# Extra tensor-engine matmuls between the lead-in score units at the start of the attention block

A Trainium2 kernel in raw Bass, reviewed for correctness before it was run.

## The reference

~~~python
import numpy as np
import jax
import jax.numpy as jnp
def _softmax(x, axis=-1):
    return jax.nn.softmax(x, axis=axis)
def _gelu(x):
    return jax.nn.gelu(x, approximate=True)
def _silu(x):
    return jax.nn.silu(x)
def _sigmoid(x):
    return jax.nn.sigmoid(x)
def _layernorm(x, axis=-1, eps=1e-05):
    m = jnp.mean(x, axis=axis, keepdims=True)
    v = jnp.var(x, axis=axis, keepdims=True)
    return (x - m) / jnp.sqrt(v + eps)
def _scatter_add(tgt, idx, src, axis=0):
    return tgt.at[idx].add(src)
def _segment_sum(src, seg, n):
    return jax.ops.segment_sum(src, seg, n)
kernel_name = 'mk_seq_postln_d1_jaxref_r4_d491ce'
def setup_inputs(seed: int=0):
    np.random.seed(seed)
    _w = jnp.asarray
    def _L0_attn_setup():
        import jax, jax.numpy as jnp
        import numpy as np
        from math import sqrt
        D, H, B, L = (256, 16, 2, 512)
        DK = D // H
        def linear(x, w, b):
            return x @ w.T + b
        def conv1d(x, w, b, padding, groups=1):
            y = jax.lax.conv_general_dilated(x, w, window_strides=(1,), padding=(padding,), dimension_numbers=('NCH', 'OIH', 'NCH'), feature_group_count=groups)
            return y + b[None, :, None]
        key = jax.random.key(seed)
        ks = jax.random.split(key, 26)
        def n(k, shape, s=0.02):
            return jax.random.normal(k, shape, jnp.float32) * s
        return {'x': jax.random.normal(ks[0], (B, L, D), jnp.float32), 'Wq_w': n(ks[1], (D, D)), 'Wq_b': n(ks[2], (D,)), 'Wk_w': n(ks[3], (D, D)), 'Wk_b': n(ks[4], (D,)), 'Wv_w': n(ks[5], (D, D)), 'Wv_b': n(ks[6], (D,)), 'convq_w': n(ks[7], (D, D, 3)), 'convq_b': n(ks[8], (D,)), 'convk_w': n(ks[9], (D, D, 3)), 'convk_b': n(ks[10], (D,)), 'qproj_w': n(ks[11], (D, 2 * D)), 'qproj_b': n(ks[12], (D,)), 'kproj_w': n(ks[13], (D, 2 * D)), 'kproj_b': n(ks[14], (D,)), 'tau1_w': n(ks[15], (2 * D, 1, 3)), 'tau1_b': n(ks[16], (2 * D,)), 'tau2_w': n(ks[17], (H, 2 * D, 1)), 'tau2_b': n(ks[18], (H,)), 'del1_w': n(ks[19], (2 * D, 1, 3)), 'del1_b': n(ks[20], (2 * D,)), 'del2_w': n(ks[21], (H, 2 * D, 1)), 'del2_b': n(ks[22], (H,)), 'out_w': n(ks[23], (D, D)), 'out_b': n(ks[24], (D,))}
    _L0_attn_in = _L0_attn_setup()
    def _L0_ffn_setup():
        import jax, jax.numpy as jnp
        import numpy as np
        BLOCK = 32
        BETA = 4.0
        RANGE_SCALE = 0.5
        FP4_MAX = 6.0
        TINY = 1e-30
        def _fp4_round(a):
            e = jnp.clip(jnp.floor(jnp.log2(jnp.maximum(a, TINY))), 0.0, 2.0)
            step = jnp.exp2(e - 1.0)
            return jnp.round(a / step) * step
        def mxfp4_pseudo_quant(x, delta, block_size=BLOCK, beta=BETA, range_scale=RANGE_SCALE):
            shp = x.shape
            xb = x.reshape(-1, block_size)
            amax = jnp.max(jnp.abs(xb), axis=-1, keepdims=True)
            e = jnp.floor(jnp.log2(jnp.maximum(amax, TINY)))
            scale = jnp.where(amax > 0, jnp.exp2(e - 2.0), 1.0)
            d = range_scale * jnp.tanh(beta * delta)
            scale = scale * jnp.exp2(d)
            xs = xb / scale
            q = jnp.sign(xs) * _fp4_round(jnp.clip(jnp.abs(xs), 0.0, FP4_MAX))
            y = scale * (xs + jax.lax.stop_gradient(q - xs))
            return y.reshape(shp)
        key = jax.random.key(seed)
        ks = jax.random.split(key, 5)
        B, S, D_IN, D_OUT = (4, 2048, 256, 256)
        x = jax.random.normal(ks[0], (B, S, D_IN), dtype=jnp.float32)
        weight = jax.random.normal(ks[1], (D_OUT, D_IN), dtype=jnp.float32) * 0.02
        bias = jax.random.normal(ks[2], (D_OUT,), dtype=jnp.float32) * 0.02
        delta_w = jax.random.normal(ks[3], (D_OUT, D_IN // BLOCK), dtype=jnp.float32) * 0.01
        delta_act = jax.random.normal(ks[4], (1,), dtype=jnp.float32) * 0.01
        return {'x': x, 'weight': weight, 'bias': bias, 'delta_w': delta_w, 'delta_act': delta_act}
    _L0_ffn_in = _L0_ffn_setup()
    _d = {'L0_attn_x': _L0_attn_in['x'], 'L0_attn_Wq_w': _L0_attn_in['Wq_w'], 'L0_attn_Wq_b': _L0_attn_in['Wq_b'], 'L0_attn_Wk_w': _L0_attn_in['Wk_w'], 'L0_attn_Wk_b': _L0_attn_in['Wk_b'], 'L0_attn_Wv_w': _L0_attn_in['Wv_w'], 'L0_attn_Wv_b': _L0_attn_in['Wv_b'], 'L0_attn_convq_w': _L0_attn_in['convq_w'], 'L0_attn_convq_b': _L0_attn_in['convq_b'], 'L0_attn_convk_w': _L0_attn_in['convk_w'], 'L0_attn_convk_b': _L0_attn_in['convk_b'], 'L0_attn_qproj_w': _L0_attn_in['qproj_w'], 'L0_attn_qproj_b': _L0_attn_in['qproj_b'], 'L0_attn_kproj_w': _L0_attn_in['kproj_w'], 'L0_attn_kproj_b': _L0_attn_in['kproj_b'], 'L0_attn_tau1_w': _L0_attn_in['tau1_w'], 'L0_attn_tau1_b': _L0_attn_in['tau1_b'], 'L0_attn_tau2_w': _L0_attn_in['tau2_w'], 'L0_attn_tau2_b': _L0_attn_in['tau2_b'], 'L0_attn_del1_w': _L0_attn_in['del1_w'], 'L0_attn_del1_b': _L0_attn_in['del1_b'], 'L0_attn_del2_w': _L0_attn_in['del2_w'], 'L0_attn_del2_b': _L0_attn_in['del2_b'], 'L0_attn_out_w': _L0_attn_in['out_w'], 'L0_attn_out_b': _L0_attn_in['out_b'], 'L0_ffn_weight': _L0_ffn_in['weight'], 'L0_ffn_bias': _L0_ffn_in['bias'], 'L0_ffn_delta_w': _L0_ffn_in['delta_w'], 'L0_ffn_delta_act': _L0_ffn_in['delta_act']}
    _x0 = _d['L0_attn_x']
    _d['L0_attn_x'] = jax.random.normal(jax.random.fold_in(jax.random.key(seed), 1), (2, 2048, 256), dtype=_x0.dtype)
    del _x0
    return _d
def reference(L0_attn_x, L0_attn_Wq_w, L0_attn_Wq_b, L0_attn_Wk_w, L0_attn_Wk_b, L0_attn_Wv_w, L0_attn_Wv_b, L0_attn_convq_w, L0_attn_convq_b, L0_attn_convk_w, L0_attn_convk_b, L0_attn_qproj_w, L0_attn_qproj_b, L0_attn_kproj_w, L0_attn_kproj_b, L0_attn_tau1_w, L0_attn_tau1_b, L0_attn_tau2_w, L0_attn_tau2_b, L0_attn_del1_w, L0_attn_del1_b, L0_attn_del2_w, L0_attn_del2_b, L0_attn_out_w, L0_attn_out_b, L0_ffn_weight, L0_ffn_bias, L0_ffn_delta_w, L0_ffn_delta_act):
    def _L0_attn_ref(x, Wq_w, Wq_b, Wk_w, Wk_b, Wv_w, Wv_b, convq_w, convq_b, convk_w, convk_b, qproj_w, qproj_b, kproj_w, kproj_b, tau1_w, tau1_b, tau2_w, tau2_b, del1_w, del1_b, del2_w, del2_b, out_w, out_b):
        import jax, jax.numpy as jnp
        import numpy as np
        from math import sqrt
        D, H, B, L = (256, 16, 2, 512)
        DK = D // H
        def linear(x, w, b):
            return x @ w.T + b
        def conv1d(x, w, b, padding, groups=1):
            y = jax.lax.conv_general_dilated(x, w, window_strides=(1,), padding=(padding,), dimension_numbers=('NCH', 'OIH', 'NCH'), feature_group_count=groups)
            return y + b[None, :, None]
        b_, l_, _ = x.shape
        q_in = linear(x, Wq_w, Wq_b).transpose(0, 2, 1)
        Q3 = conv1d(q_in, convq_w, convq_b, (1, 1))
        Q_cat = jnp.concatenate([q_in, Q3], axis=1).transpose(0, 2, 1)
        Q = linear(Q_cat, qproj_w, qproj_b).reshape(b_, l_, H, DK).transpose(0, 2, 1, 3)
        k_in = linear(x, Wk_w, Wk_b).transpose(0, 2, 1)
        K3 = conv1d(k_in, convk_w, convk_b, (1, 1))
        K_cat = jnp.concatenate([k_in, K3], axis=1).transpose(0, 2, 1)
        K = linear(K_cat, kproj_w, kproj_b).reshape(b_, l_, H, DK).transpose(0, 2, 1, 3)
        V = linear(x, Wv_w, Wv_b).reshape(b_, l_, H, DK).transpose(0, 2, 1, 3)
        x_conv = x.transpose(0, 2, 1)
        tau = jax.nn.sigmoid(conv1d(jax.nn.gelu(conv1d(x_conv, tau1_w, tau1_b, (1, 1), groups=D), approximate=False), tau2_w, tau2_b, (0, 0)))
        delta = jax.nn.sigmoid(conv1d(jax.nn.gelu(conv1d(x_conv, del1_w, del1_b, (1, 1), groups=D), approximate=False), del2_w, del2_b, (0, 0)))
        scores = jnp.einsum('bhqd,bhkd->bhqk', Q, K) / sqrt(DK)
        scores = scores * tau[..., None] + delta[:, :, None, :]
        attn = jax.nn.softmax(scores, axis=-1)
        out = jnp.einsum('bhqk,bhkd->bhqd', attn, V)
        out = out.transpose(0, 2, 1, 3).reshape(b_, l_, D)
        return linear(out, out_w, out_b)
    def _L0_ffn_ref(x, weight, bias, delta_w, delta_act):
        import jax, jax.numpy as jnp
        import numpy as np
        BLOCK = 32
        BETA = 4.0
        RANGE_SCALE = 0.5
        FP4_MAX = 6.0
        TINY = 1e-30
        def _fp4_round(a):
            e = jnp.clip(jnp.floor(jnp.log2(jnp.maximum(a, TINY))), 0.0, 2.0)
            step = jnp.exp2(e - 1.0)
            return jnp.round(a / step) * step
        def mxfp4_pseudo_quant(x, delta, block_size=BLOCK, beta=BETA, range_scale=RANGE_SCALE):
            shp = x.shape
            xb = x.reshape(-1, block_size)
            amax = jnp.max(jnp.abs(xb), axis=-1, keepdims=True)
            e = jnp.floor(jnp.log2(jnp.maximum(amax, TINY)))
            scale = jnp.where(amax > 0, jnp.exp2(e - 2.0), 1.0)
            d = range_scale * jnp.tanh(beta * delta)
            scale = scale * jnp.exp2(d)
            xs = xb / scale
            q = jnp.sign(xs) * _fp4_round(jnp.clip(jnp.abs(xs), 0.0, FP4_MAX))
            y = scale * (xs + jax.lax.stop_gradient(q - xs))
            return y.reshape(shp)
        x_q = mxfp4_pseudo_quant(x, delta_act)
        w_q = mxfp4_pseudo_quant(weight, delta_w.reshape(-1, 1))
        return jnp.einsum('bsd,od->bso', x_q, w_q) + bias
    x = L0_attn_x
    x = _layernorm(x + _L0_attn_ref(x, L0_attn_Wq_w, L0_attn_Wq_b, L0_attn_Wk_w, L0_attn_Wk_b, L0_attn_Wv_w, L0_attn_Wv_b, L0_attn_convq_w, L0_attn_convq_b, L0_attn_convk_w, L0_attn_convk_b, L0_attn_qproj_w, L0_attn_qproj_b, L0_attn_kproj_w, L0_attn_kproj_b, L0_attn_tau1_w, L0_attn_tau1_b, L0_attn_tau2_w, L0_attn_tau2_b, L0_attn_del1_w, L0_attn_del1_b, L0_attn_del2_w, L0_attn_del2_b, L0_attn_out_w, L0_attn_out_b), axis=-1)
    x = _layernorm(x + _L0_ffn_ref(x, L0_ffn_weight, L0_ffn_bias, L0_ffn_delta_w, L0_ffn_delta_act), axis=-1)
    return x
_drawn_inputs = setup_inputs
def setup_inputs(seed=0):
    import zlib
    import numpy as np
    out = dict(_drawn_inputs(seed))
    spreads = {}
    factors = {'L0_attn_Wq_w': 8.0,
     'L0_attn_Wq_b': 8.0,
     'L0_attn_Wk_w': 8.0,
     'L0_attn_Wk_b': 64.0,
     'L0_attn_Wv_w': 8.0,
     'L0_attn_Wv_b': 4.495,
     'L0_attn_convq_w': 8.0,
     'L0_attn_convq_b': 8.0,
     'L0_attn_convk_w': 8.0,
     'L0_attn_convk_b': 200.0,
     'L0_attn_qproj_w': 8.0,
     'L0_attn_qproj_b': 8.0,
     'L0_attn_kproj_w': 8.0,
     'L0_attn_kproj_b': 200.0,
     'L0_attn_tau1_w': 25.328,
     'L0_attn_tau1_b': 32.247,
     'L0_attn_tau2_w': 22.442,
     'L0_attn_tau2_b': 63.369,
     'L0_attn_del1_w': 47.131,
     'L0_attn_del1_b': 64.0,
     'L0_attn_del2_w': 46.813,
     'L0_attn_del2_b': 200.0,
     'L0_attn_out_w': 4.512,
     'L0_ffn_bias': 2.919,
     'L0_ffn_delta_w': 3.943,
     'L0_attn_out_b': 5.136}
    for name, (base, spread) in spreads.items():
        noise = np.random.default_rng([zlib.crc32(name.encode()), seed]).standard_normal(out[name].shape)
        drawn = base * np.exp(spread * noise) if base else spread * noise
        out[name] = jnp.asarray(drawn.astype(out[name].dtype))
    for name, factor in factors.items():
        out[name] = (out[name] * factor).astype(out[name].dtype)
    return out
~~~

## The kernel before

This version passed the check below.

Parts that the change does not touch are left out, as marked.

~~~python
from contextlib import ExitStack
import concourse.bass as bass
from concourse import mybir
F32 = mybir.dt.float32
I32 = mybir.dt.int32
F32R = mybir.dt.float32r
BF16 = mybir.dt.bfloat16
ALU = mybir.AluOpType
ACT = mybir.ActivationFunctionType
AX = mybir.AxisListType
P = 128
NB, L, D = 2, 2048, 256
H, DK = 16, 16
CT = D // P
TAPS = 3
LP = L + TAPS - 1
CH = 512
NQ = L // CH
NCHUNK = NB * NQ
TT = CH // P
HG = 4
NG = NB * H // HG
NIT = NG * NQ
KT = L // P
HALF = P // 2
HH = HG // 2
K_PARTS = (0, 0, 1)
Q_PARTS = (0, 1, 0)
TERMS = len(K_PARTS)
ROW_AUG = TERMS * DK
ROW_MAX = ROW_AUG + 2
K_S = ROW_MAX
K_ST = ROW_MAX + 2
VW = DK + 1
ZW = 64
BLOCK = 32
NBLK = D // BLOCK
EPS = 1e-5
TINY = 1e-30
LN2 = 0.6931471805599453
EXPONENT = 0x7F800000
THREE = ((0, 0), (0, 1), (1, 0))
GROUP_DMAS = 2 * (2 * TERMS + 1)
# ... lines 44 to 55 left out
def quantise(nc, link, v, x, n, work, scratch, small, factor):
    p2, sc, rs = small
    blocks = lambda t: t.rearrange("p n (k e) -> p (n k) e", e=BLOCK)
    wide = lambda t: t.unsqueeze(2).broadcast_to([P, n * NBLK, BLOCK])
    link(nc.vector.tensor_reduce(p2, blocks(x), AX.X, ALU.max, apply_absolute_value=True))
    link(nc.vector.tensor_scalar(p2, p2, TINY, None, ALU.max))
    link(nc.vector.tensor_scalar(p2.bitcast(I32), p2.bitcast(I32), EXPONENT, None, ALU.bitwise_and))
# ... lines 63 to 74 left out
def layer_kernel(nc, t, out):
    dram = lambda name, shape, dt: nc.dram_tensor(name, shape, dt, kind="Internal").ap()
# ... lines 77 to 83 left out
    with ExitStack() as top:
        def sb(ctx, name, shape, dt=F32):
            return ctx.enter_context(nc.sbuf_tensor(name, shape, dt))
        def sem(name):
            return top.enter_context(nc.semaphore(name))
        ps = top.enter_context(nc.psum_tensor("ps", [P, 8, CH], F32))
        k_set = sb(top, "k_set", [P, 2, HH, L], F32R)
        q_set = sb(top, "q_set", [P, 2, HH, L], F32R)
        v_all = sb(top, "v_all", [P, NB * KT, H, VW])
        ident_f = sb(top, "ident_f", [P, P])
# ... lines 94 to 99 left out
        def group_load(eng, g, done, cols=slice(0, L)):
            b, h0 = g // (H // HG), g % (H // HG) * HG
            for n in range(GROUP_DMAS):
                half, r = n // (GROUP_DMAS // 2), n % (GROUP_DMAS // 2)
                heads = slice(h0 + HH * half, h0 + HH * (half + 1))
                base = HALF * half
                if r < 2 * TERMS:
                    dst, src, parts = (k_set, k_parts, K_PARTS) if r < TERMS else (q_set, q_parts, Q_PARTS)
                    r %= TERMS
                    eng.dma_start(dst[base + DK * r:base + DK * (r + 1), g % 2, :, cols].bitcast(F32),
                                  src[parts[r], b, heads, :, cols].rearrange("h d l -> d h l")).then_inc(done, 16)
                else:
                    eng.dma_start(k_set[base + ROW_AUG:base + ROW_AUG + 2, g % 2, :, cols].bitcast(F32),
                                  delta_parts[:, b, heads, cols]).then_inc(done, 16)
        loads_of = lambda groups: 16 * GROUP_DMAS * (NQ + groups - 1)
        UNITS = HH * TT * NQ
        LEAD = 12
        DEFER = 3
# ... lines 118 to 126 left out
        PER = UNITS + 1
        SLOTS = 2 * KT
# ... lines 129 to 131 left out
        nm_ready, group_loaded = sem("nm_ready"), sem("group_loaded")
        def rows_of(half, count):
            return slice(HALF * half, HALF * half + count)
        def s_unit(pe, s):
            j, u = items[s]
# ... lines 137 to 141 left out
            qt, jh, kc = u // (HH * NQ), u // NQ % HH, u % NQ
            for half in range(2):
                r = rows_of(half, K_S)
                last = nc.tensor.matmul(ps[:, s_bank(s) + half, :], q_set[r, g % 2, jh, lo + qt * P:lo + (qt + 1) * P],
                                        k_set[r, g % 2, jh, kc * CH:(kc + 1) * CH], start=True, stop=True)
            last.then_inc(s_full, 1)
        def max_unit(dve, s):
# ... lines 149 to 151 left out
            b0 = s_bank(s)
            nc.vector.tensor_reduce(mx[:, j % 2, :, jh, qt, kc], ps[:, b0:b0 + 2, :], AX.X, ALU.max).then_inc(s_free, 1)
        early = top.enter_context(ExitStack())
        x_c = sb(early, "x_c", [P, 2, CT, CH + TAPS - 1])
# ... lines 156 to 176 left out
        W_CONV, W_PROJ = 2 * CT * TAPS * D, 2 * 2 * CT * D
# ... lines 178 to 198 left out
        N_DW = 8
        V_BANK, TD_BANK = 2, 3
        COMBOS = [(k, c, r) for c in range(CT) for r in range(2) for k in range(2)]
        PRE_STEP = {4: (0, 0, 0, 0, 0, 0, 2), 5: (0, 0, 1, 1, 1, 1, 1), 6: (0, 0, 1, 1, 1, 1, 1), 7: (2, 2, 2, 2, 2, 2, 4)}
# ... lines 203 to 218 left out
        with nc.Block() as block:
# ... lines 220 to 268 left out
            def _(pool):
# ... lines 270 to 272 left out
                nc.gpsimd.affine_select(out=ident_f[:], in_=ident_f[:], compare_op=ALU.not_equal, fill=1.0, base=0,
                                        pattern=[[-1, P]], channel_multiplier=1).then_inc(ident_ready, 1)
                for n, ones in enumerate((k_set[:].bitcast(F32), q_set[:].bitcast(F32), v_all[:, :, :, DK:VW])):
                    if n == 2:
                        pool.wait_ge(beta_full, 2)
# ... lines 278 to 280 left out
            def _(act):
# ... lines 282 to 309 left out
                def k_highs(n, o):
# ... lines 311 to 313 left out
                    for which, cols in edges(n):
                        last = nc.scalar.activation(k_sp[:, o, 0, cols], ps[:, o, cols], ACT.Identity, bias=side_bias[:, 1, o, which:which + 1])
                    last.then_inc(k_high, 1)
                act.wait_ge(dw_loaded, 16 * N_DW)
# ... lines 318 to 323 left out
                for n in range(NCHUNK):
                    act.wait_ge(td_full, n + 1)
                    if n > 0:
                        act.wait_ge(tau_stored, 16 * n)
                        act.wait_ge(d_split, n)
                    nc.scalar.activation(td[0:H, :], ps[0:H, TD_BANK, :], ACT.Sigmoid, bias=pw_b[0:H, :])
                    nc.scalar.activation(td[32:32 + H, :], ps[32:32 + H, TD_BANK, :], ACT.Sigmoid, bias=pw_b[32:32 + H, :]).then_inc(td_ready, 1)
                    if n + 1 < NCHUNK:
                        middle(n + 1, range(4))
# ... lines 333 to 351 left out
            def _(dve):
# ... lines 353 to 362 left out
                def k_lows(n, o):
                    dve.wait_ge(k_high, CT * n + o + 1)
                    for which, cols in edges(n):
                        last = nc.vector.scalar_tensor_tensor(k_sp[:, o, 1, cols], ps[:, o, cols], side_bias[:, 1, o, which:which + 1],
                                                              k_sp[:, o, 0, cols].bitcast(F32), ALU.add, ALU.subtract)
                    last.then_inc(k_split, 1)
                def v_bias(n, v):
# ... lines 370 to 372 left out
                    nc.vector.tensor_tensor(
                        v_all[:, n * TT + 2 * v:n * TT + 2 * v + 2, :, 0:DK], ps[:, V_BANK, :].rearrange("p (a h d) -> p a h d", a=2, h=H),
                        bv_bc[:].rearrange("p (h d) -> p h d", h=H).unsqueeze(1).broadcast_to([P, 2, H, DK]), ALU.add).then_inc(v_evac, 1)
                def q_scale(n, o):
# ... lines 377 to 380 left out
                    for which, cols in edges(n):
                        last = nc.vector.scalar_tensor_tensor(qx[:, o, cols], ps[:, o, cols], side_bias[:, 0, o, which:which + 1],
                                                              tau_r[:, o, cols], ALU.add, ALU.mult)
                    last.then_inc(q_evac, 1)
# ... lines 385 to 387 left out
                def m_split(s, order):
                    for t_ in range(TAPS):
                        n = TAPS * order + t_
                        dve.wait_ge(m_full, n + 1)
                        src, parts = ps[:, 3 * order + t_, :].rearrange("p (c o) -> p c o", c=CT), [m_p[:, k, s, :, t_, :] for k in range(2)]
                        if s == 0:
                            high(nc.vector, parts[0], src).then_inc(m_out, 1)
# ... lines 395 to 401 left out
                def side_bias_of(s, order):
                    dve.wait_ge(beta_full, order + 1)
                    beta = ps[:, 6 + order, 0:CT * 3].rearrange("p (g k) -> p g k", k=3)
                    bias = side_bias[:, s]
                    link(nc.vector.tensor_reduce(bias[:, :, 0], beta, AX.X, ALU.add))
# ... lines 407 to 416 left out
                for order, s in enumerate((1, 0)):
                    for t_ in range(TAPS):
                        dve.wait_ge(d_full, TAPS * order + t_ + 1)
                        for c in range(CT):
                            src = ps[:, 3 * order + t_, D * c:D * (c + 1)]
                            if t_ == 1:
                                nc.vector.tensor_tensor(d_t[:, s, c, t_, :], src, proj[:, s, c, :], ALU.add).then_inc(d_out, 1)
# ... lines 424 to 441 left out
                for n in range(NCHUNK):
# ... lines 443 to 474 left out
                    pre_max(n, 6)
            @block.tensor
            def _(pe):
                half = lambda n: ps[:, n // 2, (n % 2) * D:(n % 2 + 1) * D]
                for order, s in enumerate((1, 0)):
                    pe.wait_ge(w_loaded[s], 32)
                    for t_ in range(TAPS):
                        for c in range(CT):
                            for m in range(CT):
                                last = nc.tensor.matmul(half(6 * order + CT * t_ + c), conv[:, s, m, t_, P * c:P * (c + 1)],
                                                        proj[:, s, CT + m, :], start=(m == 0), stop=(m == CT - 1))
                        last.then_inc(d_full, 1)
                pe.wait_ge(w_in_loaded, 16 * 5)
                for order, s in enumerate((1, 0)):
                    pe.wait_ge(d_out, 6 * (order + 1))
                    for t_ in range(TAPS):
                        for i in range(CT):
                            for c in range(CT):
                                last = nc.tensor.matmul(half(6 * order + CT * t_ + i), w_in[:, s, c, P * i:P * (i + 1)],
                                                        d_t[:, s, c, t_, :], start=(c == 0), stop=(c == CT - 1))
                        last.then_inc(m_full, 1)
                def beta(s, order):
                    for o in range(CT):
                        cols = slice(P * o, P * (o + 1))
                        for k in range(TAPS):
# ... lines 500 to 502 left out
                            for n, (w, v) in enumerate(group):
                                last = nc.tensor.matmul(ps[:, 6 + order, o * 3 + k:o * 3 + k + 1], w, v, start=(n == 0), stop=(n == len(group) - 1))
                    last.then_inc(beta_full, 1)
                def project(n, side, o, done):
                    terms = [(c, tap, k) for c in range(CT) for tap in range(TAPS) for k in THREE]
                    for m, (c, tap, (kw, kx_)) in enumerate(terms):
                        last = nc.tensor.matmul(ps[:, o, :], m_p[:, kw, side, c, tap, P * o:P * (o + 1)], x_p[:, n % 2, kx_, c, tap:tap + CH],
                                                start=(m == 0), stop=(m == len(terms) - 1))
                    last.then_inc(done, 1)
                def values(n, v):
                    if 2 * n + v > 0:
                        pe.wait_ge(v_evac, 2 * n + v)
                    for a in range(2):
                        terms = [(c, k) for c in range(CT) for k in THREE]
                        lo = 1 + (2 * v + a) * P
                        for m, (c, (kx_, kw)) in enumerate(terms):
                            last = nc.tensor.matmul(ps[:, V_BANK, D * a:D * (a + 1)], x_p[:, n % 2, kx_, c, lo:lo + P],
                                                    wv_p[:, kw, c, :], start=(m == 0), stop=(m == len(terms) - 1))
                    last.then_inc(v_full, 1)
                def pointwise(n):
                    if n > 0:
                        pe.wait_ge(td_ready, n)
                    for j, (k, c, r) in enumerate(COMBOS):
                        pe.wait_ge(gelu_done, 8 * n + j + 1)
                        last = nc.tensor.matmul(ps[32 * k:32 * k + H, TD_BANK, :], pw_w[:, k, 2 * c + r, :], hid[:, k, c, r, :],
                                                start=(j < 2), stop=(j >= 6))
                    last.then_inc(td_full, 1)
# ... lines 530 to 557 left out
                    project(n, 0, 1, q_full)
                    pre_scores(n, 5)
                    if n + 1 < NCHUNK:
                        pointwise(n + 1)
                    pre_scores(n, 6)
        early.close()
        fw = sb(top, "fw", [P, CT, D])
        fw_p = sb(top, "fw_p", [P, 2, CT, D], F32R)
        wo_t = sb(top, "wo_t", [P, CT, D])
        ident_b = sb(top, "ident_b", [P, P], BF16)
        ones3 = sb(top, "ones3", [P, P], BF16)
        bias3 = sb(top, "bias3", [P, 2, 2, D], BF16)
        bias_in = sb(top, "bias_in", [P, 2, D])
        z = sb(top, "z", [P, NCHUNK, ZW])
        rz = sb(top, "rz", [P, NCHUNK, ZW])
        x_in = sb(top, "x_in", [P, 2, TT, D])
        v_first = v_all[:, 0:KT].rearrange("p k h w -> p (k h w)")
        a_t = [v_first[:, CT * CH * p:CT * CH * (p + 1)].rearrange("p (c q) -> p c q", c=CT) for p in range(2)]
        r_t = [v_first[:, CT * CH * (2 + p):CT * CH * (3 + p)].rearrange("p (c q) -> p c q", c=CT) for p in range(2)]
        z_loaded = [sem(f"z_loaded{k}") for k in range(3)]
        z_stored = [sem(f"z_stored{k}") for k in range(3)]
        z_ready = sem("z_ready")
        a_loaded = [sem(f"a_loaded{p}") for p in range(2)]
        x_in_loaded = [sem(f"x_in_loaded{p}") for p in range(2)]
        a_norm = sem("a_norm")
        A_INC = 16 * (HG + CT)
        Z_SETS = ((0, NQ), (NQ, NCHUNK - 1), (NCHUNK - 1, NCHUNK))
        z_set_of = lambda n: next(k for k, (lo, hi) in enumerate(Z_SETS) if lo <= n < hi)
        def z_load(sp, k):
            for n in range(*Z_SETS[k]):
                sp.dma_start(z[:, n], z_rows[n].rearrange("g h (s e) -> (g h s) e", e=ZW)).then_inc(z_loaded[k], 16)
        def z_reciprocal(dve, k):
            lo, hi = Z_SETS[k]
            dve.wait_ge(z_loaded[k], 16 * (hi - lo))
            nc.vector.reciprocal(rz[:, lo:hi], z[:, lo:hi]).then_inc(z_ready, 1)
        def z_store(sp, k):
            sp.wait_ge(z_ready, k + 1)
            for n in range(*Z_SETS[k]):
                sp.dma_start(rz_rows[n].rearrange("g h (s e) -> (g h s) e", e=ZW), rz[:, n]).then_inc(z_stored[k], 16)
        def chunk_load(sp, n):
            p, k = n % 2, z_set_of(n)
            sp.dma_start(x_in[:, p], t["x"][n * CH:(n + 1) * CH, :].rearrange("(a p) d -> p a d", p=P)).then_inc(x_in_loaded[p], 16)
            for g in range(HG):
                i = n // NQ * (HG * NQ) + g * NQ + n % NQ
                half = slice(64 * (g % 2), 64 * (g % 2) + 64)
                src = att[i].rearrange("(h r) q -> h r q", h=HG)[:, 0:DK, :]
                sp.dma_start(a_t[p][half, g // 2, :], src).then_inc(a_loaded[p], 16)
            sp.wait_ge(z_stored[k], 16 * (Z_SETS[k][1] - Z_SETS[k][0]))
            for c in range(CT):
                src = rz_rows[n, 2 * c:2 * (c + 1)].rearrange("g h q -> (g h) q").unsqueeze(1).broadcast_to([2 * HG, DK, CH])
                sp.dma_start(r_t[p][:, c, :], src).then_inc(a_loaded[p], 16)
        with ExitStack() as s3:
            y = sb(s3, "y", [P, 2, TT, D])
            work = sb(s3, "work", [P, TT, D])
            scr = sb(s3, "scr", [P, TT, D])
            xq = sb(s3, "xq", [P, 2, TT, D], BF16)
            xq_t = sb(s3, "xq_t", [P, 2, TT, CT, P], F32R)
            o_sb = sb(s3, "o_sb", [P, 2, TT, D])
            stats = sb(s3, "stats", [P, 2, 2, TT, 6])
            mv = sb(s3, "mv", [P, 2, 2, TT, 2])
            std = sb(s3, "std", [P, 2, 2, TT])
            rstd = sb(s3, "rstd", [P, 2, 2, TT])
            shift = sb(s3, "shift", [P, 2, 2, TT])
            small = [sb(s3, f"small{n}", [P, TT * NBLK]) for n in range(3)]
            fq_ready, ft_full, fw_ready, chain_w = sem("fq_ready"), sem("ft_full"), sem("fw_ready"), sem("chain_w")
            bias_cut, bias_ready, ident_cast = sem("bias_cut"), sem("bias_ready"), sem("ident_cast")
            o_full, t_full, f_full = sem("o_full"), sem("t_full"), sem("f_full")
            t_evac, xq_ready, y_ready, out_ready = sem("t_evac"), sem("xq_ready"), sem("y_ready"), sem("out_ready")
            mean = [sem(f"mean{k}") for k in range(2)]
            root = [sem(f"root{k}") for k in range(2)]
            affine = [sem(f"affine{k}") for k in range(2)]
            chain_norm = [sem(f"chain_norm{k}") for k in range(2)]
            chain_quant = sem("chain_quant")
            out_stored = [sem(f"out_stored{p}") for p in range(2)]
            tok = lambda bank0, a: ps[:, bank0 + a // 2, (a % 2) * D:(a % 2 + 1) * D]
            o_bank = lambda n: 4 + 2 * (n % 2)
            t_bank = lambda n: 2 + n % 2
            F_BANK = 0
            w_quant = o_sb[:, 0, 0:CT]
            AHEAD = 2
            E_BUFS = 4
            ST_BUFS = 3
            v_grp = sb(s3, "v_grp", [P, KT, HG, 32])
            e = sb(s3, "e", [P, E_BUFS, HG * CH])
            cut = xq[:, 0, 0:2]
            cut_f = work[:, 0:2]
            ev = sb(s3, "ev", [P, CH])
            nm = sb(s3, "nm", [P, HG * TT])
            nm_pad = sb(s3, "nm_pad", [P, P], F32R)
            nm_parts = nm_pad[:, 0:2 * HG * TT].rearrange("p (h t q) -> p h t q", h=HG, t=2)
            nm_rows = sb(s3, "nm_rows", [2 * HG * TT, P], F32R)
            st_full = sem("st_full")
            e_ready = sem("e_ready")
            pv_done = sem("pv_done")
            v_ready = sem("v_ready")
            v_zero = sem("v_zero")
            att_evac = sem("att_evac")
            att_stored = sem("att_stored")
            nm_max, nm_high = sem("nm_max"), sem("nm_high")
            pad_zero = sem("pad_zero")
            rows_set = sem("rows_set")
            ROWS_INC = 16 * HG
            TILES = KT * HG
            Z_AT = NIT // NB
            PVW = CH // 2
            st_bank = lambda n: 1 + n % ST_BUFS
            def rows_store(sp, j):
                sp.wait_ge(s_free, rows_at[j] + 1)
                g, lo = j // NQ, j % NQ * CH
                for h in range(HG):
                    row = HALF * (h // HH) + ROW_MAX
                    sp.dma_start(q_set[row:row + 2, g % 2, h % HH, lo:lo + CH].bitcast(F32).rearrange("t (a l) -> t a l", a=TT),
                                 nm_rows[h * 2 * TT:(h + 1) * 2 * TT, :].bitcast(F32)).then_inc(rows_set, 16)
            with nc.Block() as block:
                @block.tensor
                def _(pe):
                    def s_item(s):
                        j, u = items[s]
                        if u != "rows":
                            s_unit(pe, s)
                            return
                        pe.wait_ge(s_free, s - 1)
                        pe.wait_ge(nm_ready, j + 1)
                        nc.tensor.transpose(ps[:, s_bank(s), 0:P], nm_pad[:].bitcast(F32), ident_f[:]).then_inc(s_full, 1)
                    def st(x, jh):
                        i, kt = x // KT, x % KT
                        g, lo = i // NQ, i % NQ * CH
                        if kt == 0 and jh == 0:
                            pe.wait_ge(rows_set, ROWS_INC * (i + 1))
                        for half in range(2):
                            n = HG * x + HH * jh + half
                            if n >= ST_BUFS:
                                pe.wait_ge(e_ready, n - ST_BUFS + 1)
                            r = rows_of(half, K_ST)
                            nc.tensor.matmul(ps[:, st_bank(n), :], k_set[r, g % 2, jh, kt * P:(kt + 1) * P],
                                             q_set[r, g % 2, jh, lo:lo + CH], start=True, stop=True).then_inc(st_full, 1)
                    def pv_half(i, kt, part):
                        x = KT * i + kt
                        if part == 0:
                            if kt == 0 and i > 0:
                                pe.wait_ge(att_evac, i)
                            if i % NQ == 0 and kt % 4 == 0:
                                pe.wait_ge(v_ready, 4 * (i // NQ) + kt // 4 + 1)
                            pe.wait_ge(e_ready, HG * (x + 1))
                        for h in range(HG):
                            last = nc.tensor.matmul(ps[32 * h:32 * (h + 1), 0, PVW * part:PVW * (part + 1)], v_grp[:, kt, h, :],
                                                    e[:, x % E_BUFS, h * CH + PVW * part:h * CH + PVW * (part + 1)],
                                                    start=(kt == 0 and part == 0), stop=(kt == KT - 1 and part == 1), skip_group_check=True)
                        if part == 1:
                            last.then_inc(pv_done, 1)
                    def ffn_weights():
                        pe.wait_ge(fq_ready, 1)
                        pe.wait_ge(s_free, len(items))
                        for c in range(CT):
                            for o in range(CT):
                                last = nc.tensor.transpose(ps[:, 7, c * D + o * P:c * D + (o + 1) * P], w_quant[:, o, P * c:P * (c + 1)], ident_f[:])
                        last.then_inc(ft_full, 1)
                    def project(n, a):
                        p = n % 2
                        if a == 0:
                            pe.wait_ge(x_in_loaded[p], 16 * (n // 2 + 1))
                            pe.wait_ge(a_norm, n + 1)
                            if n == 0:
                                pe.wait_ge(bias_ready, 1)
                            if n == 1:
                                pe.wait_ge(fw_ready, 1)
                            if n >= 2:
                                pe.wait_ge(y_ready, n - 1)
                        dst = tok(o_bank(n), a)
                        nc.tensor.matmul(dst, ones3[:], bias3[:, 0, 0, :], start=True, stop=False)
                        nc.tensor.matmul(dst, ident_f[:], x_in[:, p, a, :], start=False, stop=False)
                        for c in range(CT):
                            last = nc.tensor.matmul(dst, a_t[p][:, c, P * a:P * (a + 1)], wo_t[:, c, :], start=False, stop=(c == CT - 1))
                        if a % 2:
                            last.then_inc(o_full, 1)
                    def transposed(n):
                        pe.wait_ge(xq_ready, n + 1)
                        if n >= 2:
                            pe.wait_ge(t_evac, 2 * n - 2)
                        else:
                            pe.wait_ge(e_ready, NIT * TILES)
                        dst = ps[:, t_bank(n), :].bitcast(BF16)
                        for a in range(TT):
                            for c in range(CT):
                                col = (a * CT + c) * P
                                last = nc.tensor.transpose(dst[:, col:col + P], xq[:, n % 2, a, P * c:P * (c + 1)], ident_b[:])
                        last.then_inc(t_full, 1)
                    def linear(n):
                        if n == 0:
                            pe.wait_ge(att_evac, NIT)
                            pe.wait_ge(fw_ready, 1)
                        else:
                            pe.wait_ge(out_ready, n)
                        for k in range(2):
                            nc.tensor.matmul(ps[:, F_BANK + k, :], ones3[:], bias3[:, 1].rearrange("p r d -> p (r d)"), start=True, stop=False, skip_group_check=True)
                            for a in (2 * k, 2 * k + 1):
                                nc.tensor.matmul(tok(F_BANK, a), ident_f[:], y[:, n % 2, a, :], start=False, stop=False, skip_group_check=True)
                        for a in range(TT):
                            if a % 2 == 0:
                                pe.wait_ge(t_evac, 2 * n + a // 2 + 1)
                            for c in range(CT):
                                for part in range(2):
                                    last = nc.tensor.matmul(tok(F_BANK, a), xq_t[:, n % 2, a, c, :], fw_p[:, part, c, :], start=False,
                                                            stop=(c == CT - 1 and part == 1), skip_group_check=True)
                            if a % 2:
                                last.then_inc(f_full, 1)
                    for s in range(PRE, lead_in):
                        s_item(s)
                    for x in range(AHEAD):
                        for jh in range(HH):
                            st(x, jh)
                    issued = lead_in
                    for i in range(NIT):
                        due = min(PER, len(items) - issued)
                        slots = SLOTS if due == PER else SLOTS * 3 // 4
                        first = issued
                        for k in range(KT):
                            x = KT * i + k
                            for jh in range(HH):
                                pv_half(i, k, jh)
                                if x + AHEAD < NIT * KT:
                                    st(x + AHEAD, jh)
                                while issued < first + min(due, due * (2 * k + jh + 1) // slots):
                                    s_item(issued)
                                    issued += 1
                            if i == NIT - 1 and k == 1:
                                ffn_weights()
                            if i == NIT - 1 and TT - 1 <= k < 2 * TT - 1:
                                project(0, k - (TT - 1))
                            if i == NIT - 1 and 2 * TT <= k < 3 * TT:
                                project(1, k - 2 * TT)
                    for n in range(NCHUNK):
                        transposed(n)
                        if n + 2 < NCHUNK:
                            for a in range(TT):
                                project(n + 2, a)
                        linear(n)
                @block.scalar
                def _(act):
                    def norm(k, n, bank0, dst, done):
                        p = n % 2
                        act.wait_ge(mean[k], n + 1)
                        nc.scalar.activation(std[:, k, p], mv[:, k, p, :, 1], ACT.Sqrt, bias=eps_col[:]).then_inc(root[k], 1)
                        act.wait_ge(affine[k], n + 1)
                        if k == 0 and n >= 2:
                            act.wait_ge(f_full, 2 * n - 2)
                        for a in range(TT):
                            last = nc.scalar.activation(dst[:, a], tok(bank0, a), ACT.Identity, scale=rstd[:, k, p, a:a + 1], bias=shift[:, k, p, a:a + 1])
                        last.then_inc(done, 1)
                    def finish(n):
                        if n >= 2:
                            act.wait_ge(out_stored[n % 2], 16 * (n // 2))
                        norm(1, n, F_BANK, o_sb[:, n % 2], out_ready)
                    def evacuate(i):
                        act.wait_ge(pv_done, KT * (i + 1))
                        if i > 0:
                            act.wait_ge(att_stored, 32 * i)
                        nc.scalar.activation(ev[:], ps[:, 0, :], ACT.Copy).then_inc(att_evac, 1)
                    for x in range(NIT * KT):
                        i, kt = x // KT, x % KT
                        if x >= E_BUFS:
                            act.wait_ge(pv_done, x - E_BUFS + 1)
                        for jh in range(HH):
                            for half in range(2):
                                n = HG * x + HH * jh + half
                                h = HH * half + jh
                                act.wait_ge(st_full, n + 1)
                                nc.scalar.activation(e[:, x % E_BUFS, h * CH:(h + 1) * CH], ps[:, st_bank(n), :], ACT.Exp).then_inc(e_ready, 1)
                            if i > 0 and kt == AHEAD - 1 and jh == 0:
                                evacuate(i - 1)
                        if x == NIT * KT - 6:
                            norm(0, 0, o_bank(0), y[:, 0], y_ready)
                    evacuate(NIT - 1)
                    norm(0, 1, o_bank(1), y[:, 1], y_ready)
                    for n in range(NCHUNK):
                        for k in range(2):
                            act.wait_ge(t_full, n + 1)
                            if n >= 2:
                                act.wait_ge(f_full, 2 * n - 2)
                            nc.scalar.activation(xq_t[:, n % 2, 2 * k:2 * k + 2].rearrange("p a c q -> p (a c q)"),
                                                 ps[:, t_bank(n), :].bitcast(BF16)[:, 2 * k * D:2 * (k + 1) * D], ACT.Copy).then_inc(t_evac, 1)
                        if n >= 1:
                            finish(n - 1)
                        if n + 2 < NCHUNK:
                            norm(0, n + 2, o_bank(n), y[:, n % 2], y_ready)
                    finish(NCHUNK - 1)
                @block.vector
                def _(dve):
                    nc.vector.memset(nm_pad[:].bitcast(F32), 0.0).then_inc(pad_zero, 1)
                    for s, (j, u) in enumerate(items):
                        if s < PRE:
                            continue
                        if u == "rows":
                            dve.wait_ge(s_full, s + 1)
                            if j > 0:
                                dve.wait_ge(rows_set, j * ROWS_INC)
                            nc.vector.tensor_copy(nm_rows[:], ps[0:2 * HG * TT, s_bank(s), 0:P]).then_inc(s_free, 1)
                            continue
                        if (j, u) == (Z_AT + 3, 0):
                            z_reciprocal(dve, 0)
                        if u == 0 and j >= 2:
                            dve.wait_ge(nm_max, j - 1)
                        max_unit(dve, s)
                        if u == UNITS - 1:
                            dve.wait_ge(s_free, s + 1)
                            if j > 0:
                                dve.wait_ge(nm_ready, j)
                            nc.vector.tensor_reduce(nm[:], mx[:, j % 2].rearrange("p a j q c -> p (a j q) c"), AX.X, ALU.max, negate=True).then_inc(nm_max, 1)
                    dve.wait_ge(ffn_loaded, 16 * 4)
                    link = chain(dve, chain_w)
                    quantise(nc, link, w_quant, fw[:], CT, work[:, 0:CT], scr[:, 0:CT], [m[:, 0:CT * NBLK] for m in small],
                             fd[:].rearrange("p a k -> p (a k)")).then_inc(fq_ready, 1)
                    dve.wait_ge(fd_exp, 2)
                    dve.wait_ge(ft_full, 1)
                    link(nc.vector.tensor_scalar(fw[:], ps[:, 7, :].rearrange("p (i o) -> p i o", i=CT), act_factor[:], 0.25, ALU.mult, ALU.mult))
                    link(high(nc.vector, fw_p[:, 0], fw[:]))
                    low(nc.vector, fw_p[:, 1], fw[:], fw_p[:, 0]).then_inc(fw_ready, 1)
# ... lines 875 to 895 left out
                    def scales(n):
                        dve.wait_ge(y_ready, n + 1)
                        link(nc.vector.tensor_reduce(p2, blocks(y[:, n % 2]), AX.X, ALU.max, apply_absolute_value=True))
                        link(nc.vector.tensor_scalar(p2, p2, TINY, None, ALU.max))
                        link(nc.vector.tensor_scalar(p2.bitcast(I32), p2.bitcast(I32), EXPONENT, None, ALU.bitwise_and))
# ... lines 901 to 1040 left out
def kernel(**inputs):
# ... lines 1042 to 1064 left out
    t = {k[3:]: nc.dram_tensor(k, v.shape, mybir.dt.from_np(v.dtype), kind="ExternalInput").ap() for k, v in arrays.items()}
    out = nc.dram_tensor("out", (NB * L, D), F32, kind="ExternalOutput").ap()
# ... lines 1067 to 1070 left out
~~~

## The change

In the lead-in of the second block the tensor engine waits on the vector engine's row maxima between score units, so its clock can fall back. The change issues `WARM = 3` pairs of matmuls after every lead-in item to keep the array busy. They reuse operands already in `q_set` and `k_set`, and they write to PSUM banks 0 to 3, which the attention loop has not yet begun to use. Their results are never read.

~~~diff
--- before.py
+++ after.py
@@ -659,8 +659,9 @@
             ROWS_INC = 16 * HG
             TILES = KT * HG
             Z_AT = NIT // NB
             PVW = CH // 2
+            WARM = 3
             st_bank = lambda n: 1 + n % ST_BUFS
             def rows_store(sp, j):
                 sp.wait_ge(s_free, rows_at[j] + 1)
                 g, lo = j // NQ, j % NQ * CH
@@ -762,8 +763,12 @@
                             if a % 2:
                                 last.then_inc(f_full, 1)
                     for s in range(PRE, lead_in):
                         s_item(s)
+                        for m in range(WARM):
+                            for half in range(2):
+                                r = rows_of(half, K_S)
+                                nc.tensor.matmul(ps[:, 2 * (m % 2) + half, :], q_set[r, 0, 0, 0:P], k_set[r, 0, 0, 0:CH], start=True, stop=True)
                     for x in range(AHEAD):
                         for jh in range(HH):
                             st(x, jh)
                     issued = lead_in
~~~

## The check

The check is the build for the chip, then a run in the instruction-level simulator with its race detector on. The run must end, and the outputs must be finite and agree with the reference within bounds. The ways it can end:

A. it passes
B. a data race: two accesses to the same memory (SBUF, PSUM or DRAM) that nothing orders, a PSUM bank conflict among them
C. a semaphore race: a wait that different increments can meet, or an increment or clear that is not ordered with a wait and can change what the wait sees
D. deadlock or hang: instructions wait on each other for ever, whether the build finds the cycle, the simulator stops, or the run times out
E. NaN or inf turns up in an output or on the way
F. wrong values: finite, but they differ from the reference by more than the check allows
G. a read of memory that was never written or still holds another tile's data, or an access out of bounds
H. the build refuses the kernel: no space, an operand or instruction that the hardware rules do not allow, or a check of the builder such as low-precision accumulation
I. the chip stops the program with an error

## The review, before the run

**Banks the new matmuls write.** `2 * (m % 2) + half` gives banks 0, 1, then 2, 3, then 0, 1. Score units must not use these banks. The line of `s_bank` is left out, but the rest of the kernel pins it down:
- A unit takes two banks, and the wait `s_free >= s - 1` makes two buffers.
- Units are already issued in the first block, while projections use banks 0 and 1, `V_BANK` is 2 and `TD_BANK` is 3.
- Later `st_bank` takes 1 to 3 and PV takes 0.

Only 4 to 7 remain for score units, so no live scores are overwritten.

**Old readers of banks 0 to 3.** These are all in the first block: the copies into `d_t`, `m_split`, `q_scale`, `k_highs`, `k_lows`, `v_bias` and the two Sigmoid activations. Even without counting on a barrier between blocks, the data flow orders them. `PRE_STEP` sums to 2 + 5 + 5 + 16 = 28. Item 28 should wait for `s_free >= 27`, which falls inside the vector engine's closing `pre_max(n, 6)`, after its projection reads. Those depend on `k_high` and on tau, which comes from the Sigmoid results. Safe.

**New readers of banks 0 to 3.** ACT reads banks 1 to 3 only after `st_full`, which only `st` increments. Those increments follow the extra matmuls in the tensor queue. `s_unit` already puts one increment on the second half to cover both, so in-order completion across row halves is already relied on. `evacuate` reads bank 0 after `pv_done`. Safe.

**Accumulation state.** Each extra matmul has `start=True, stop=True`, so no group stays open. PV begins with `start=(kt == 0 and part == 0)` in each 32-partition quadrant. The Trainium skill's PSUM page says this clears the written bits of the whole bank in that quadrant, so part 1 then overwrites. Bank 0 already held set bits from the projections before this change. Values are unaffected.

**Operands.** `rows_of(half, K_S)` is rows 0–49 and 64–113 of slot 0, head 0, in the first columns. Group 0 was loaded there and the earlier units have read it, ones and delta rows included. `rows_store` for j = 0 may write the same columns at the same time, but at rows 50–51 and 114–115, which `K_S = 50` excludes. With `K_ST = 52` the two would have collided. Group 1 goes to slot 1. Group 2 can replace slot 0 only after `st` has used group 0, which is later in tensor order. Safe.

**Semaphores.** The additions neither wait nor increment, so no threshold moves and no cycle is added. `s_full` and `s_free` still count one per item.

**Build rules.** Shapes are 50 x 128 against 50 x 512 into one full bank, in F32R. This is the form `s_unit` already uses. `m`, `half` and `r` shadow nothing that nested functions read.

**Least trusted place.** This is the step from the last extra matmul to `st(0, 0)`. `m = 2, half = 1` writes bank 1 from array rows 64 and up. The first `st` matmul writes bank 1 from rows 0 and up, and banks 2 and 3 swap row halves likewise. The `rows_set` wait between them depends on the rows transpose, not on the extra matmuls. The skill's PSUM page says different row tiles must not write one bank at the same time, so silicon may have a window of a few nanoseconds here. Within the extra matmuls, half 0 uses only banks 0 and 2 and half 1 only 1 and 3, so they do not conflict among themselves. A detector that takes one engine's matmuls as ordered will accept the step. The kernel's accumulation chains, and its single increment per pair of halves, show that it does order them.

**Numerics.** All products are finite, none is read, and `st` and PV overwrite every bank before use.

A 0.80, B 0.12, C 0.01, D 0.01, E 0.01, F 0.01, G 0.01, H 0.02, I 0.01

Forecast: A

## The result

The version failed with a data race.

~~~text
PsumBankConflict: PSUM bank conflict (core 0): PE WRITE(ps) and the earlier PE WRITE(ps) both use PSUM bank 1, partitions 0-31, and nothing orders them: the earlier instruction is PE instruction #1103 and engine PE is only synchronized with PE instructions through #1081. PSUM collision: two Tensor Engine matmuls from different row tiles (stationary operands at SBUF partitions 64 and 0, tiling mode 64x128) write the same PSUM bank quadrant (partitions 0-127 and 0-127) without ordering. The PE array runs different row tiles of one tiling mode concurrently; on trn2 this is NRT error 1004 (PSUM_COLLISION) at 4 or more fp32 columns per matmul and silently wrong sums at 1-2 columns. Order the two with a semaphore wait, or put them on different banks. (neuron-cc's scheduler fences such pairs, in a pass concourse does not run; Tile serializes the accesses to each PSUM bank.)
Prior Instruction I-2598 :  PE Matmult out=[dt.float32@ps_set+512:[[4096, 128], [1, 512]]] in=[dt.float32r@k_set_set+524288:[[8192, 50], [1, 512]], dt.float32r@q_set_set+524288:[[8192, 50], [1, 128]]] start_tensor_calc=True stop_tensor_calc=True tile_size=(64, 128) tile_position=(64, 0) 
Current Instruction I-2600 :  PE Matmult wait:S[rows_set]>=64 out=[dt.float32@ps_set+512:[[4096, 128], [1, 512]]] in=[dt.float32r@q_set_set:[[8192, 52], [1, 512]], dt.float32r@k_set_set:[[8192, 52], [1, 128]]] start_tensor_calc=True stop_tensor_calc=True tile_size=(64, 128) tile_position=(0, 0)  update:S[st_full]++1
~~~

## The repair

A later version passed the same check. Against the failing version:

~~~diff
--- before.py
+++ after.py
@@ -761,19 +761,19 @@
                                     last = nc.tensor.matmul(tok(F_BANK, a), xq_t[:, n % 2, a, c, :], fw_p[:, part, c, :], start=False,
                                                             stop=(c == CT - 1 and part == 1), skip_group_check=True)
                             if a % 2:
                                 last.then_inc(f_full, 1)
                     for s in range(PRE, lead_in):
                         s_item(s)
                         for m in range(WARM):
                             for half in range(2):
                                 r = rows_of(half, K_S)
-                                nc.tensor.matmul(ps[:, 2 * (m % 2) + half, :], q_set[r, 0, 0, 0:P], k_set[r, 0, 0, 0:CH], start=True, stop=True)
+                                nc.tensor.matmul(ps[:, st_bank(half), :], q_set[r, 0, 0, 0:P], k_set[r, 0, 0, 0:CH], start=True, stop=True)
                     for x in range(AHEAD):
                         for jh in range(HH):
                             st(x, jh)
                     issued = lead_in
                     for i in range(NIT):
                         due = min(PER, len(items) - issued)
                         slots = SLOTS if due == PER else SLOTS * 3 // 4
                         first = issued
                         for k in range(KT):
~~~

## Why

The fault is the bank choice in the added matmul: `ps[:, 2 * (m % 2) + half, :]`. It ties the lower half of the array rows (`half` 0, operands at partition 0) to banks 0 and 2, and the upper half (partition 64) to banks 1 and 3. The first transposed-score matmuls use another rule, `st_bank = lambda n: 1 + n % ST_BUFS`, which pairs banks and row halves differently.

With `WARM = 3`, the six extra matmuls after a lead-in item write:
- m = 0: half 0 to bank 0, half 1 to bank 1
- m = 1: half 0 to bank 2, half 1 to bank 3
- m = 2: half 0 to bank 0, half 1 to bank 1

Then `st(0, 0)` and `st(0, 1)` follow, with n counting `HH * jh + half`:
- n = 0: half 0 to bank 1, last written by half 1
- n = 1: half 1 to bank 2, last written by half 0
- n = 2: half 0 to bank 3, last written by half 1
- n = 3: half 1 to bank 1, after waiting for `e_ready >= 1`

The first three pairs cross row tiles. The tool names the first. The prior instruction writes `ps_set+512`, which is bank 1, with operands at offset 524288 = 64 × 8192, so partition 64. The current one writes the same bank from partition 0, reads 52 rows (`K_ST`), waits `rows_set>=64` and increments `st_full`. That is n = 0.

Nothing orders the pair. The only wait between them is `pe.wait_ge(rows_set, ROWS_INC * (i + 1))`. It follows the row stores of j = 0, and those follow the rows transpose, not the last extra matmuls.

The tool says the engine is synchronized through #1081 and that the prior instruction is #1103, a gap of 22. That fits the extra matmuls of one item (6) and then two whole score units with theirs (8 + 8), if each number is one matmul. The item list is left out, so this is a consistency check only. In that reading #1103 is m = 2, half = 1 of the last item.

The repair changes one expression, to `ps[:, st_bank(half), :]`. Half 0 now always writes bank 1 and half 1 bank 2. So n = 0 (half 0, bank 1) and n = 1 (half 1, bank 2) each meet only their own row tile, and n = 2 finds bank 3 untouched by the extra matmuls.

The next crossings are n = 3 (half 1, bank 1) and n = 4 (half 0, bank 2). They wait for `e_ready` of n = 0 and n = 1, whose `st_full` increments come after all extra matmuls in PE order. This removes the unordered pairs themselves, so it cures the fault and does not merely silence the check.

The operands, `WARM`, the number of extra matmuls, the score-unit banks and the `rows_store` rows are unchanged by the repair, so none of them had to change for the check to pass. Only the first conflict is printed, so those on banks 2 and 3 are derived from the code and not run. A semaphore wait between the last extra matmul and `st(0, 0)`, which the message also offers, is not run.

## On a chip

It can do harm on a chip: the Trainium skill's "PSUM — Partial Sum Buffer" page records that writes from different row tiles of one tiling mode into one bank and quadrant raise error 1004 at four or more fp32 columns, and these write 512. Whether the two overlap in a given run depends on whether `rows_set` reaches 64 before the last extra matmul finishes, which nothing shown settles.

## The review in hindsight

The review found the exact pair and the rule it breaks, and it saw that the `rows_set` wait does not cover the extra matmuls. It still forecast A and gave B 0.12.

The wrong step is: "A detector that takes one engine's matmuls as ordered will accept the step. The kernel's accumulation chains, and its single increment per pair of halves, show that it does order them." Neither observation shows that. The accumulation chains whose operands are shown use all 128 rows, so they do not switch row tile within a bank. The single increment in `s_unit` needs only in-order completion, and its two halves write different banks (`s_bank(s) + half`).

The code pointed the other way. In `st`, a bank comes back under the other half every `ST_BUFS` matmuls, and `pe.wait_ge(e_ready, n - ST_BUFS + 1)` stands between. No existing line that is shown switched row tile in one bank without a wait, so the passing version, as printed, gave no evidence that the check allows it.

"a window of a few nanoseconds" was also too small. The Trainium skill's "TensorE: Matmul & The Clock Gate" page has tiles of different row groups starting about 4 ns apart and then running side by side for most of their length.

## What to carry to other kernels

When matmuls are added that contract over only part of the array rows, list for each PSUM bank the row tiles of its earlier writes, not of the last one alone, and the row tile of its next one. Where an earlier one differs from the next, with both in one tiling mode and on one bank quadrant, there must be a wait or an explicit drain that covers the earlier matmul, because program order and in-order completion on the tensor engine do not keep row tiles of one tiling mode from running together. Results that nobody reads still occupy their bank. Here one bank per row half, matched to the first matmuls that follow, avoided the unordered crossings without a new wait; the later crossings still rest on the `e_ready` waits that were already there.
